# A change to a kernel

A Trainium2 kernel in Tile. Each change is traced through the code before it is run; then its result is given, and at the end why.

## The inputs

From the reference program:

~~~python
kernel_name = 'mk_adaln_attn_ffn_d2_seqx_r4_9a46e1'
~~~

The reference program's inputs, by name, type and shape:

~~~text
x: float32 [8, 512, 256]
cond_512: float32 [8, 128]
itok_BxS_0_999: int32 [8, 512]
itok_BxS_0_4: int32 [8, 512]
cond_64: float32 [8, 64]
fside_Bx32_0: float32 [8, 32]
mask_BxS_ik0: int32 [8, 512]
L0_cond_k_aff_w: float32 [256, 128]
L0_cond_k_aff_b: float32 [256]
L0_cond_k_w: float32 [256, 256]
L0_cond_k_b: float32 [256]
L0_cond_o_aff_w: float32 [256, 128]
L0_cond_o_aff_b: float32 [256]
L0_cond_o_w: float32 [256, 256]
L0_cond_o_b: float32 [256]
L0_attn_w_qkv: float32 [768, 256]
L0_attn_b_qkv: float32 [768]
L0_attn_w1_write: float32 [64, 256]
L0_attn_w2_write: float32 [64, 256]
L0_attn_w1_read: float32 [64, 256]
L0_attn_w2_read: float32 [64, 256]
L0_attn_w_out: float32 [256, 256]
L0_attn_b_out: float32 [256]
L0_attn_decay_logits: float32 [16]
L0_attn_bias_scale: float32 [16]
L0_cond2_pw_g: float32 [250, 256]
L0_cond2_pw_b: float32 [250, 256]
L0_cond2_cp_g: float32 [5, 256]
L0_cond2_cp_b: float32 [5, 256]
L0_cond2_tm_g: float32 [5, 256]
L0_cond2_tm_b: float32 [5, 256]
L0_cond2_ms_g: float32 [3, 256]
L0_cond2_ms_b: float32 [3, 256]
L0_cond2_mem_W1: float32 [128, 256]
L0_cond2_mem_b1: float32 [256]
L0_cond2_mem_W2: float32 [256, 256]
L0_cond2_mem_b2: float32 [256]
L0_cond2_mem_g: float32 [256]
L0_cond2_mem_be: float32 [256]
L0_cond2_noi_W1: float32 [64, 256]
L0_cond2_noi_b1: float32 [256]
L0_cond2_noi_W2: float32 [256, 256]
L0_cond2_noi_b2: float32 [256]
L0_cond2_noi_g: float32 [256]
L0_cond2_noi_be: float32 [256]
L0_cond2_res_W1: float32 [32, 256]
L0_cond2_res_b1: float32 [256]
L0_cond2_res_W2: float32 [256, 256]
L0_cond2_res_b2: float32 [256]
L0_cond2_res_g: float32 [256]
L0_cond2_res_be: float32 [256]
L0_cond2_int_W1: float32 [1536, 256]
L0_cond2_int_b1: float32 [256]
L0_cond2_int_W2: float32 [256, 256]
L0_cond2_int_b2: float32 [256]
L0_cond2_int_g: float32 [256]
L0_cond2_int_be: float32 [256]
L0_cond2_aw: float32 [6]
L0_ffn_Wr: float32 [256, 8]
L0_ffn_br: float32 [8]
L0_ffn_W1: float32 [8, 256, 1024]
L0_ffn_b1: float32 [8, 1024]
L0_ffn_W2: float32 [8, 1024, 256]
L0_ffn_b2: float32 [8, 256]
L1_cond_down_project: float32 [256, 64]
L1_cond_down_gamma: float32 [128, 64]
L1_cond_down_beta: float32 [128, 64]
L1_cond_up_project: float32 [64, 256]
L1_cond_up_gamma: float32 [128, 256]
L1_cond_up_beta: float32 [128, 256]
L1_attn_Wq: float32 [256, 256]
L1_attn_bq: float32 [256]
L1_attn_Wk: float32 [256, 256]
L1_attn_bk: float32 [256]
L1_attn_Wv: float32 [256, 256]
L1_attn_bv: float32 [256]
L1_attn_Wo: float32 [256, 256]
L1_attn_bo: float32 [256]
L1_attn_orf: float32 [64, 16]
L1_cond2_W_dec: float32 [128, 7710]
L1_cond2_b_dec: float32 [7710]
L1_cond2_V: float32 [30, 256]
L1_ffn_weight_q: int8 [256, 256]
L1_ffn_weight_scale: float32 [256]
L1_ffn_bias: float32 [256]
~~~

## The kernel

This version passes the check below. Parts that the changes do not touch are left out, as marked.

~~~python
import itertools
from contextlib import ExitStack
import numpy as np
import concourse.bass as bass
import concourse.tile as tile
from concourse import mybir
from concourse._compat import with_exitstack
from concourse.masks import make_identity
F32 = mybir.dt.float32
BF16 = mybir.dt.bfloat16
I32 = mybir.dt.int32
I8 = mybir.dt.int8
# ... lines 13 to 15 left out
P = 128
NB = 8
S = 512
NT = 4
D = 256
H = 16
DH = 16
# ... lines 23 to 33 left out
def tile_kernel(ctx: ExitStack, tc: tile.TileContext, t, out):
# ... lines 35 to 37 left out
    def pool(ctx, name, bufs=1, side="left", space=None):
# ... lines 39 to 42 left out
    def pin(ins):
        if pinned[0] is not None:
            tc.add_manual_dep(ins.ins, pinned[0].ins.name,
# ... lines 46 to 48 left out
        pinned[0] = ins
# ... lines 50 to 84 left out
    def stage_a1(ctx):
        cp = pool(ctx, "a1c")
        wk = pool(ctx, "a1w", 2)
        xp = pool(ctx, "a1x", 1, "right")
# ... lines 89 to 93 left out
            return ps_mm.tile([P, 512], F32, tag="mm", name=name)
# ... lines 95 to 107 left out
        dlp = load(xp, "dlp", [P, 4])
        bsp = load(xp, "bsp", [P, 4])
        dl = bc(cp, "dl", H)
        eps8 = cp.tile([P, 1], F32, tag="eps8", name="eps8")
        nc.vector.memset(eps8, 1e-8)
        def style(nm, aff, affb, wT):
# ... lines 114 to 119 left out
            yield st
# ... lines 121 to 132 left out
            yield dm
# ... lines 134 to 147 left out
        raw = xp.tile([P, H, 64], F32, tag="raw", name="raw")
        nc.vector.tensor_copy(raw.rearrange("p h n -> p (h n)"), eq[:, 16:17].to_broadcast([P, H * 64]))
# ... lines 150 to 179 left out
        class Cond:
            def __init__(self, b):
                self.b = b
                self.T, self.Tb, self.Vt, self.mx, self.C, self.E = {}, {}, {}, {}, {}, {}
            def load(self):
                b = self.b
                self.xT = load_xT(b) if b else xT0
                self.wm = scaled(b, "wm", kwT, st_k) if b else wm0
            def keys(self, oc):
                b = self.b
                if oc == 0:
                    self.kxF = xp.tile([P, 2, S], F32, tag="big", bufs=2, name=f"kxF{b}")
                ps = mm("kx_ps")
                for c in range(2):
                    pmm(ps, self.wm[:, c, oc * P:(oc + 1) * P], self.xT[:, c], start=c == 0, stop=c == 1)
                nc.scalar.activation(self.kxF[:, oc], ps, AF.Identity, bias=kb[:, oc:oc + 1], scale=dmk[:, oc, b:b + 1])
                if oc == 1:
                    kxd = dr.tile([D, S], F32, tag="kxd", name=f"kxd{b}")
                    ond = self.ond = dr.tile([D, S], F32, tag="ond", name=f"ond{b}")
                    nc.sync.dma_start(out=rows(kxd, 2), in_=self.kxF)
                    self.kxv = kxd.rearrange("(h d) s -> d h s", d=DH)
                    self.onv = ond.rearrange("(h d) s -> d h s", d=DH)
            def raws(self, u):
                for j in range(NT):
                    lo = j * P + u * 64
                    nc.sync.dma_start(out=raw[g16[j]], in_=self.kxv[:, :, lo:lo + 64])
            def spread(self, u):
                T = self.T[u] = xp.tile([P, 2 * NSL, 64], F32, tag="T", bufs=2, name="T")
                Tb = self.Tb[u] = xp.tile([P, 2 * NSL, 64], BF16, tag="Tb", bufs=1, name="Tb")
                nc.scalar.copy(T.rearrange("p g (h t) -> p g h t", t=4), rawv)
                nc.gpsimd.tensor_copy(Tb, T)
            def turned(self, u):
                T = self.T[u]
                Vt = self.Vt[u] = xp.tile([P, NSL, P], F32, tag="Vt", bufs=2, name="Vt")
                for half in range(2):
                    ps = mm("Vt_ps")
                    for i in range(4):
                        ptr(ps[:, i * P:(i + 1) * P], T[:, (half * 4 + i) * 2:(half * 4 + i) * 2 + 2].rearrange("p g r -> p (g r)"), ident)
                    nc.scalar.copy(Vt[:, half * 4:half * 4 + 4].rearrange("p s e -> p (s e)"), ps)
            def gram(self, ps, M, js):
                for sl in range(NSL):
                    for a in range(2):
                        for j in js:
                            m = M[g16[j], 2 * sl + a]
                            pmm(ps[j][h64[a], sl * 64:(sl + 1) * 64], m, m, start=False, stop=sl == NSL - 1)
            def largest(self, u, js):
                if js[0] == 0:
                    self.mx[u] = xp.tile([P, NT, NSL], F32, tag="kmx", bufs=2, name="kmx")
                mx = self.mx[u]
                ps = {j: ps_qk.tile([P, S], F32, tag="qk", name="ks_b") for j in js}
                for j in js:
                    pmm(ps[j], othLf[g32[j]], othRf[g32[j]], start=True, stop=False)
                self.gram(ps, self.Tb[u], js)
                for j in js:
                    nc.vector.tensor_reduce(mx[:, j], ps[j].rearrange("p (s q) -> p s q", q=64), AX.X, ALU.max)
                if js[0] == 2:
                    nc.vector.tensor_scalar(nmk[:, :, 8:8 + NSL], mx, -1.0, None, ALU.mult)
            def shift(self, u):
                pst = ps_mm.tile([P, S], BF16, tag="mm", name="nmk_t")[:, :P]
                ptr(pst, nmk.rearrange("p j e -> p (j e)"), identb)
                MT = xp.tile([P, P], BF16, tag="MT", bufs=2, name="MT")
                nc.scalar.copy(MT, pst)
                C = self.C[u] = []
                for a in range(2):
                    c = xp.tile([P, NSL, 64], BF16, tag=f"C{a}", bufs=1, name=f"C{a}")
                    nc.gpsimd.tensor_tensor(c, pick, MT[:, h64[a]].unsqueeze(1).to_broadcast([P, NSL, 64]), ALU.mult)
                    C.append(c.rearrange("p s q -> p (s q)"))
            def weights(self, u, js):
                ps = {j: ps_qk.tile([P, S], F32, tag="qk", name="ks_f") for j in js}
                for a in range(2):
                    for j in js:
                        pmm(ps[j][h64[a]], bothf[g32[j]], self.C[u][a][g32[j]], start=True, stop=False)
# ... lines 252 to 258 stand in the diff
                on, Vt, E = self.on, self.Vt[u], self.E
                ps = mm("ko_ps")
                for sl in range(NSL):
                    for j in range(NT):
                        pmm(ps[g32[j], sl * 64:(sl + 1) * 64], Vt[h64[a], sl, g32[j]],
                            E[j][h64[a], sl * 64:(sl + 1) * 64], start=sl == 0, stop=sl == NSL - 1)
                z = xp.tile([P, S], F32, tag="z", bufs=1, name="z")
                nc.vector.transpose(z, ps)
                zv = z.rearrange("p (n x) -> p n x", x=32)
                rz = xp.tile([P, 16], F32, tag="rz", bufs=2, name="rz")
                nc.vector.reciprocal(rz, zv[:, :, 16])
                nc.vector.tensor_tensor(zv[:, :, 0:DH], zv[:, :, 0:DH],
                                        rz.unsqueeze(2).to_broadcast([P, 16, DH]), ALU.mult)
                z2 = xp.tile([P, S], F32, tag="z2", bufs=1, name="z2")
                nc.vector.transpose(z2, z)
                nc.gpsimd.tensor_copy(on.rearrange("p h (s a t) -> p s a h t", a=2, t=4)[:, :, a],
                                      z2.rearrange("p (s h t) -> p s h t", s=NSL, t=4))
                if a == 1:
                    for j in range(NT):
                        lo = j * P + u * 64
                        nc.sync.dma_start(out=self.onv[:, :, lo:lo + 64], in_=on[g16[j]])
            def back(self):
                b = self.b
                self.oT = xp.tile([P, 2, S], F32, tag="big", bufs=2, name=f"oT{b}")
                nc.sync.dma_start(out=self.oT, in_=rows(self.ond, 2))
                self.wo = scaled(b, "wo", owT, st_o)
            def result(self, oc):
                b = self.b
                ps = mm("y_ps")
                for c in range(2):
                    pmm(ps, self.wo[:, c, oc * P:(oc + 1) * P], self.oT[:, c], start=c == 0, stop=c == 1)
                nc.vector.tensor_scalar(ys[b % 2][:, oc, 1:1 + S], ps, dmo[:, oc, b:b + 1],
                                        ob[:, oc:oc + 1], ALU.mult, ALU.add)
        L, R = (0, 1), (2, 3)
        conds = {}
        def cond(b):
            if b not in conds:
                conds[b] = Cond(b)
            return conds[b]
        c0, c1 = cond(0), cond(1)
        c0.load()
        c0.keys(0)
        c0.keys(1)
        c0.raws(0)
        c1.load()
        c1.keys(0)
        c1.keys(1)
        wB = load(xp, "wvl", [P, 2, 512], rows(t["wvl"], 2))
        bv = bc(cp, "bv", D)
        wqp = load(xp, "wqp", [P, 2, 512], rows(t["wqp"], 2))
        wkp = load(xp, "wkp", [P, 2, 512], rows(t["wkp"], 2))
        bqp = load(xp, "bqp", [P, 4])
        bkp = load(xp, "bkp", [P, 4])
        bout = bc(cp, "bout", D)
        wout = load(cp, "wout", [P, 2, D], rows(t["wout"], 2))
        for i, nm in enumerate(("pid", "cid", "mid")):
            nc.sync.dma_start(out=ids[:, i], in_=t[nm])
        nc.vector.tensor_scalar(ids[:, 1], ids[:, 1], NMS, None, ALU.mult)
        nc.vector.tensor_tensor(ids[:, 1], ids[:, 1], ids[:, 2], ALU.add)
        nc.vector.tensor_scalar(bqp, bqp, DH ** -0.5, None, ALU.mult)
        def ln_sigmoid(name, l, n):
            o = cp.tile([P, n], F32, tag=name, name=name)
            sp = wk.tile([P, H], F32, tag="sp", name="sp")[:, :n]
            nc.scalar.activation(sp, l, AF.Abs)
            nc.scalar.activation(sp, sp, AF.Exp, scale=-1.0)
            nc.scalar.activation(sp, sp, AF.Ln, bias=1.0)
# ... lines 325 to 332 stand in the diff
            for lo, hi, v in spans:
                nc.vector.memset(m[:, :, lo:hi], v)
            mf = m.rearrange("p g e -> p (g e)")
            nc.vector.tensor_tensor(mf, mf, ident, ALU.mult)
            o = cp.tile([P, 1], F32, tag=name, name=name)
            nc.vector.tensor_reduce(o, mf, AX.X, ALU.add)
            return o
# ... lines 340 to 369 stand in the diff
            nc.gpsimd.memset(sl, 0.0)
            lines.append(sl)
        vones = []
        for i in range(2):
            v1 = cp.tile([P, NT, H, 32], F32, tag=f"v1_{i}", name=f"v1_{i}")
            nc.gpsimd.memset(v1, 0.0)
            nc.gpsimd.memset(v1[:, :, :, 16:17], 1.0)
            vones.append(v1)
        above = cp.tile([P, NT * P], BF16, tag="above", name="above")
        nc.gpsimd.memset(above, 0.0)
        nc.gpsimd.affine_select(above.rearrange("p (q k) -> p q k", k=P), above.rearrange("p (q k) -> p q k", k=P),
                                pattern=[[0, NT], [-1, P]], compare_op=ALU.is_ge, fill=-1e30,
                                base=0, channel_multiplier=1)
        onesb = cp.tile([P, P], BF16, tag="onesb", name="onesb")
        nc.vector.memset(onesb, 1.0)
        nmaxs = []
        for i in range(2):
            nm = cp.tile([P, NT, 4, 32], BF16, tag=f"nm{i}", name=f"nm{i}")
            nc.gpsimd.memset(nm, 0.0)
            nmaxs.append(nm)
        maxs = []
        for i in range(2):
            mx = cp.tile([P, 4, 16], F32, tag=f"mx{i}", name=f"mx{i}")
            nc.gpsimd.memset(mx, -3e38)
            maxs.append(mx)
        def points(b):
            y = ys[b % 2]
            v1 = vones[b % 2]
            pts = xp.tile([P, 2, NT * 2 * H, 4], F32, tag="big", bufs=2, name="pts")
            for j in range(NT):
                lo = 1 + j * P
                psb = mm("vl_ps")
                for c in range(2):
                    pmm(psb[:, :448], y[:, c, lo:lo + P], wB[:, c, :448], start=c == 0, stop=c == 1)
                for c in range(2):
                    pmm(psb[:, 448:], y[:, c, lo - 1:lo - 1 + P], wB[:, c, 448:], start=c == 0, stop=c == 1)
                nc.vector.tensor_tensor(v1[:, j, :, 0:DH],
                                        psb[:, :D].rearrange("p (h d) -> p h d", d=DH),
                                        bv.rearrange("p (h d) -> p h d", d=DH), ALU.add)
                nc.scalar.copy(pts[:, :, j * 2 * H:(j + 1) * 2 * H],
                               psb[:, D:].rearrange("p (a h d) -> p a h d", a=2, d=4))
                if j < NT - 1:
                    yield
            p2, p1 = pts[:, 0], pts[:, 1]
            NL = NT * 2 * H
            L = xp.tile([P, NL, 6], F32, tag="L", name="L", bufs=1)
            M = xp.tile([P, H * 64], F32, tag="on", name="M", bufs=1)[:, :NL * 6].rearrange("p (n e) -> p n e", e=6)
            def products(eng, o, u, v, part):
                if part == 0:
                    eng.tensor_tensor(o[:, :, 0:3], u[:, :, 0:1].to_broadcast([P, NL, 3]), v[:, :, 1:4], ALU.mult)
                else:
                    eng.tensor_tensor(o[:, :, 3:5], u[:, :, 1:2].to_broadcast([P, NL, 2]), v[:, :, 2:4], ALU.mult)
                    eng.tensor_tensor(o[:, :, 5:6], u[:, :, 2:3], v[:, :, 3:4], ALU.mult)
            for part in range(2):
                products(nc.gpsimd, L, p1, p2, part)
            products(nc.vector, M, p2, p1, 0)
            yield
            products(nc.vector, M, p2, p1, 1)
            yield
            nc.vector.tensor_tensor(L, L, M, ALU.subtract)
            nc.gpsimd.tensor_tensor(M, L, L, ALU.mult)
            yield
            nrm = xp.tile([P, NL], F32, tag="nrm", name="nrm", bufs=1)
            nc.vector.tensor_reduce(nrm, M, AX.X, ALU.add)
            yield
            nc.scalar.activation(nrm, nrm, AF.Sqrt)
            nc.vector.tensor_scalar(nrm, nrm, 1e-12, None, ALU.max)
            nc.vector.reciprocal(nrm, nrm)
            units[b] = L.rearrange("p (t h) e -> p t h e", t=NT), nrm.rearrange("p (t h) -> p t h", t=NT)
            yield
        def tables(b, g):
            y = ys[b % 2]
            L, nrm = units[b]
# ... lines 443 to 446 left out
            for w, q in ((wqp, True), (wkp, False)):
                sl = lines[0 if q else 1]
                hs = slice((0 if q else H) + g * 4, (0 if q else H) + g * 4 + 4)
                for j in range(NT):
                    l6 = L[:, j, hs]
# ... lines 452 to 459 left out
                if q:
                    nc.scalar.activation(qt0, ps, AF.Identity, bias=bqp[:, g:g + 1], scale=sq[:, g:g + 1])
                    for dst, src, n in ((0, 1, 2), (3, 3, 1)):
                        nc.gpsimd.tensor_tensor(
                            qts[:, dst * P:(dst + n) * P].rearrange("p (j q) -> p j q", q=P),
                            qt0[:, src * P:(src + n) * P].rearrange("p (j q) -> p j q", q=P),
                            fq[:, g].unsqueeze(1).to_broadcast([P, n, P]), ALU.mult)
                    nc.scalar.activation(qts[:, 2 * P:3 * P], qts[:, 3 * P:], AF.Copy, scale=far[:, g:g + 1])
                else:
                    nc.vector.scalar_tensor_tensor(
                        kts.rearrange("p (j k) -> p j k", k=P), ps.rearrange("p (j k) -> p j k", k=P),
                        bkp[:, g:g + 1], fk[:, g].unsqueeze(1).to_broadcast([P, NT, P]), ALU.add, ALU.mult)
                    nc.scalar.activation(ktc, ps, AF.Copy, scale=isline)
                    nc.scalar.activation(kt1, kts[:, 0:P], AF.Copy, scale=far[:, g:g + 1])
                yield
# ... lines 475 to 519 left out
                ps = ps_mm.tile([P, S], BF16, tag="mm", name="nm_t")
# ... lines 521 to 533 left out
        class Heads:
# ... lines 535 to 537 left out
            def incidence(self, gs):
                qt0, qts, ktc, kts, kt1 = self.tabs
                for g in gs:
                    self.d[g] = ps_sd.tile([P, S], F32, tag="sd", name="sd")
                return [[((self.d[g][:, tl(k)], ktc[r32[g], tl(k)], qt0[r32[g], tl(k)]),
                          dict(start=k == 0, stop=k == 3)) for g in gs] for k in range(NT)]
            def decay(self, gs):
                for g in gs:
                    d3 = self.d[g].rearrange("p (k q) -> p k q", q=P)
                    nc.vector.tensor_tensor(d3, d3, wt[:, self.hg * 4 + g].unsqueeze(1).to_broadcast([P, NT, P]),
                                            ALU.mult)
            def scores(self, gs):
                qt0, qts, ktc, kts, kt1 = self.tabs
                kw = dict(skip_group_check=True, start=False)
                return [[((self.d[g], onesb[r32[g]], self.mt[r32[g]]), dict(stop=False, **kw)) for g in gs]] + \
                    [[((self.d[g][:, tl(k)], kts[r16[g], tl(k)], qt0[r16[g], tl(k)]), dict(stop=k == 3, **kw))
                      for g in gs] for k in range(NT)]
            def weights(self, gs):
                for g in gs:
                    e = self.ed[g] = wk.tile([P, NT, P], F32, tag="ed", name="ed", bufs=6)
                    nc.scalar.activation(e.rearrange("p k q -> p (k q)"), self.d.pop(g), AF.Exp)
                    zeroed.append(nc.gpsimd.affine_select(
                        e, e, pattern=[[0, NT], [1, P]], compare_op=ALU.is_ge, fill=0.0, base=0,
                        channel_multiplier=-1))
            def left(self, gs, part):
                qt0, qts, ktc, kts, kt1 = self.tabs
                mt = self.mt
                o = self.o = {g: ps_qk.tile([P, S], F32, tag="qk", name=f"o{part}") for g in gs}
                if part == 0:
                    return [
                        [((o[g][:, 0:3 * P], onesb[r32[g]], mt[r32[g], P:]), dict(start=True, stop=False)) for g in gs],
                        [((o[g][:, 0:P], kts[r32[g], 0:P], qts[r32[g], 0:P]), dict(start=False, stop=False)) for g in gs],
                        [((o[g][:, P:3 * P], kt1[r32[g], :], qts[r32[g], P:3 * P]), dict(start=False, stop=True)) for g in gs]]
                return [
                    [((o[g][:, 0:2 * P], onesb[r32[g]], mt[r32[g], 2 * P:]), dict(start=True, stop=False)) for g in gs],
                    [((o[g][:, 2 * P:3 * P], onesb[r32[g]], mt[r32[g], 3 * P:]), dict(start=False, stop=False)) for g in gs],
                    [((o[g][:, 0:2 * P], kts[r32[g], P:2 * P], qts[r32[g], P:3 * P]), dict(start=False, stop=False)) for g in gs],
                    [((o[g][:, 2 * P:3 * P], kts[r32[g], 2 * P:3 * P], qts[r32[g], 3 * P:]), dict(start=False, stop=True)) for g in gs]]
            def left_weights(self, gs, part):
                for g in gs:
                    e = self.eo[g, part] = wk.tile([P, 3 * P], F32, tag="eo", name="eo", bufs=10)
                    nc.scalar.activation(e, self.o[g][:, :3 * P], AF.Exp)
            def values(self):
                v1 = vones[self.b % 2]
                av = ps_qk.tile([P, S], F32, tag="qk", name="av")
                ed, eo = self.ed, self.eo
                for k, lo, hi, src, first, last in (
                        (0, 0, 1, lambda g: ed[g][:, 0], True, False),
                        (1, 1, 2, lambda g: ed[g][:, 1], False, False),
                        (2, 2, 3, lambda g: ed[g][:, 2], False, False),
                        (3, 3, 4, lambda g: ed[g][:, 3], False, False),
                        (0, 1, 4, lambda g: eo[g, 0], False, False),
                        (1, 2, 4, lambda g: eo[g, 1][:, 0:2 * P], False, False),
                        (2, 3, 4, lambda g: eo[g, 1][:, 2 * P:], False, True)):
                    for g in range(4):
                        pmm(av[r32[g], lo * P:hi * P], v1[:, k, self.hg * 4 + g], src(g), start=first, stop=last)
                self.avs = wk.tile([P, S], F32, tag="avs", name="avs", bufs=1)
                nc.vector.tensor_copy(self.avs, av)
            def gather(self):
                AO, hg = self.AO, self.hg
                pst = mm("av_t")
                for j in range(NT):
                    ptr(pst[:, j * P:(j + 1) * P], self.avs[:, j * P:(j + 1) * P], ident)
                pv4 = pst.rearrange("p (j g e) -> p j g e", j=NT, g=4)
                rd = wk.tile([P, NT, 4], F32, tag="rd", name="rd")
                nc.vector.reciprocal(rd, pv4[:, :, :, 16])
                nc.vector.tensor_tensor(
                    AO[:, :, hg * 64:(hg + 1) * 64].rearrange("p j (g d) -> p j g d", g=4),
                    pv4[:, :, :, 0:DH], rd.unsqueeze(3).to_broadcast([P, NT, 4, DH]), ALU.mult)
        def residual(b):
            xr = wk.tile([P, NT, D], F32, tag="xr", name=f"xr{b}", bufs=1)
            nc.sync.dma_start(out=xr, in_=rows(t["x"], NTILE)[:, b * NT:(b + 1) * NT])
            for j in range(NT):
                nc.gpsimd.tensor_tensor(xr[:, j], xr[:, j], bout, ALU.add)
            return xr
        def finish(b, AO, xr):
            aT = wk.tile([P, 2, S], F32, tag="aT", name="aT", bufs=1)
            for c in range(2):
                ps = mm("ao_t")
                for j in range(NT):
                    ptr(ps[:, j * P:(j + 1) * P], AO[:, j, c * P:(c + 1) * P], ident)
                nc.scalar.copy(aT[:, c], ps)
            yield
            for j in range(NT):
                ps = mm("out_ps")
                for c in range(2):
                    pmm(ps[:, :D], aT[:, c, j * P:(j + 1) * P], wout[:, c], start=c == 0, stop=c == 1)
                nc.vector.tensor_tensor(xr[:, j], xr[:, j], ps[:, :D], ALU.add)
                if j == 1:
                    yield
            stored.append(nc.sync.dma_start(out=rows(x1d[b], NT), in_=xr))
            yield
        def states():
            nc.sync.dma_start(out=aw, in_=t["aw"].partition_broadcast(P))
            names = ("mem", "noi", "res")
            rows_in = (128, 64, 32)
            small = xp.tile([P, S], F32, tag="z", bufs=1, name="small")
            cols = lambda lo, k: small[:, lo:lo + k * NB].rearrange("p (k b) -> p k b", b=NB)
            sv, hid, hex_, vT = cols(0, 3), cols(64, 6), cols(128, 6), cols(192, 6)
            w1 = xp.tile([P, 4, D], F32, tag="Vt", name="mw1", bufs=2)
            vec = [raw.rearrange("p h n -> p (h n)")[:NB].rearrange("p (i f) -> p i f", f=D),
                   xp.tile([P, 4, D], F32, tag="on", bufs=1, name="mvec")[:NB],
                   xp.tile([P, 4, D], F32, tag="T", bufs=2, name="mvec")[:NB]]
            b1 = xp.tile([P, 6], F32, tag="mb1", name="mb1", bufs=1)
            nc.sync.dma_start(out=b1, in_=t["mlp_b1"].rearrange("p u c -> p (u c)"))
            ib1 = xp.tile([P, 2], F32, tag="ib1", name="ib1", bufs=1)
            nc.sync.dma_start(out=ib1, in_=t["int_b1"])
            w2 = []
            for u, (nm, k, src) in enumerate(zip(names, rows_in, ("sT", "c64T", "fsT"))):
                nc.sync.dma_start(out=sv[:k, u], in_=t[src])
                nc.sync.dma_start(out=w1[:k, u], in_=t[nm + "_W1"])
                w = xp.tile([P, 2, D], F32, tag="kE", bufs=4, name="mw2_" + nm)
                nc.sync.dma_start(out=w, in_=rows(t[nm + "_W2"], 2))
                w2.append(w)
                for i, q in enumerate(("_b2", "_g", "_be")):
                    nc.sync.dma_start(out=vec[u][:, i], in_=t[nm + q].partition_broadcast(NB))
            iwa = xp.tile([P, 4, D], F32, tag="T", bufs=2, name="iwa")
            iwb = xp.tile([P, 4, D], F32, tag="Vt", bufs=2, name="iwb")
            nc.sync.dma_start(out=iwa, in_=rows(t["int_W1"], 12)[:, 4:8])
            nc.sync.dma_start(out=iwb[:, 0:2], in_=rows(t["int_W1"], 12)[:, 8:10])
            for _ in range(6):
                yield
            am = xp.tile([P, 1], F32, tag="am", name="am", bufs=1)
            nc.vector.tensor_reduce(am, aw, AX.X, ALU.max)
            nc.vector.tensor_scalar(aw, aw, am, None, ALU.subtract)
            nc.scalar.activation(aw, aw, AF.Exp)
            ps = mm("mh_ps")
            for u, k in enumerate(rows_in):
                for c in range(2):
                    q = 2 * u + c
                    pmm(ps[:, q * NB:(q + 1) * NB], w1[:k, u, c * P:(c + 1) * P], sv[:k, u], start=True, stop=True)
            nc.vector.tensor_tensor(hid, ps[:, :6 * NB].rearrange("p (q b) -> p q b", b=NB),
                                    b1.unsqueeze(2).to_broadcast([P, 6, NB]), ALU.add)
            nc.scalar.activation(hex_, hid, AF.Exp, scale=-1.0)
            yield
            nc.vector.tensor_reduce(am, aw, AX.X, ALU.add)
            nc.vector.reciprocal(am, am)
            nc.vector.tensor_scalar(aw, aw, am, None, ALU.mult)
            nc.vector.tensor_scalar(hex_, hex_, 1.0, None, ALU.add)
            nc.vector.reciprocal(hex_, hex_)
            nc.vector.tensor_tensor(hid, hid, hex_, ALU.mult)
            nc.gpsimd.tensor_scalar(iwa[:, 0:2], iwa[:, 0:2], aw[:, 2:3], None, ALU.mult)
            nc.gpsimd.tensor_scalar(iwa[:, 2:4], iwa[:, 2:4], aw[:, 3:4], None, ALU.mult)
            nc.gpsimd.tensor_scalar(iwb[:, 0:2], iwb[:, 0:2], aw[:, 4:5], None, ALU.mult)
            yield
            for us in ((0, 1), (2,)):
                ps = mm("mo_ps")
                for i, u in enumerate(us):
                    for c in range(2):
                        pmm(ps[:NB, i * D:(i + 1) * D], hid[:, 2 * u + c], w2[u][:, c], start=c == 0, stop=c == 1)
                for i, u in enumerate(us):
                    nc.vector.tensor_tensor(vec[u][:, 0], vec[u][:, 0], ps[:NB, i * D:(i + 1) * D], ALU.add)
            yield
            stat = layernorm_stats(wk, [vec[u][:, 0] for u in range(3)], NB)
            for u in range(3):
                nc.vector.tensor_scalar(vec[u][:, 0], vec[u][:, 0], *stat[u], ALU.subtract, ALU.mult)
                nc.vector.tensor_tensor(vec[u][:, 0], vec[u][:, 0], vec[u][:, 1], ALU.mult)
                nc.vector.tensor_tensor(vec[u][:, 0], vec[u][:, 0], vec[u][:, 2], ALU.add)
            yield
            yield
            ps = mm("mt_ps")
            for q in range(6):
                ptr(ps[:, q * NB:(q + 1) * NB], vec[q // 2][:, 0, (q % 2) * P:(q % 2 + 1) * P], ident[:NB, :NB])
            nc.vector.tensor_copy(vT.rearrange("p q b -> p (q b)"), ps[:, :6 * NB])
            yield
            ps = mm("bi_ps")
            for fc in range(2):
                for q in range(6):
                    w = (iwa[:, q] if q < 4 else iwb[:, q - 4])
                    pmm(ps[:, fc * NB:(fc + 1) * NB], w[:, fc * P:(fc + 1) * P], vT[:, q], start=q == 0, stop=q == 5)
            for fc in range(2):
                nc.vector.tensor_scalar(biasT[:, fc], ps[:, fc * NB:(fc + 1) * NB], ib1[:, fc:fc + 1], None, ALU.add)
            yield
        A, B = (0, 1), (2, 3)
        units, tabs = {}, {}
        steps = [(b, g) for b in range(NB) for g in range(4)]
        def take(gen, n=1):
# ... lines 715 to 720 stand in the diff
            c.spread(u)
            if k + 1 < len(order):
                order[k + 1][0].raws(order[k + 1][1])
            c.largest(u, L)
            c.largest(u, R)
            c.turned(u)
        front(0)
        c0.shift(0)
        for k in range(4):
            c, u = order[k]
            if k + 1 < 4:
                front(k + 1)
            c.weights(u, L)
# ... lines 734 to 739 stand in the diff
                take(point)
            c.out(u, 0)
            if k == 3:
                take(point)
            c.out(u, 1)
            if k == 1:
                c0.back()
            if k == 2:
                c0.result(0)
                c0.result(1)
        take(point, 99)
        cond(2).load()
        cond(2).keys(0)
        for st_ in steps[:2]:
            take(tables(*st_), 99)
        state = states()
        shift = RowShift(0, tabs[steps[0]])
        for gs in (A, B):
            shift.first(gs)
            shift.second(gs)
        mt = shift.done()
        none = iter(())
        last = done = None
        point = end = none
        def places(b, g):
            n = cond(b + 2) if b + 2 < NB else None
            m = cond(b + 3) if b + 3 < NB else None
            y = cond(b + 1) if b + 1 < NB else None
            out = [[] for _ in range(6)]
            def put(k, of, *calls):
                if of is not None:
                    out[k].extend(calls)
            of_n = lambda name, *a: (lambda: getattr(n, name)(*a))
            of_m = lambda name, *a: (lambda: getattr(m, name)(*a))
            of_y = lambda name, *a: (lambda: getattr(y, name)(*a))
            pt = lambda: take(point)
            fin = lambda: take(end)
            st = lambda: take(state)
            if g == 0:
                put(0, n, of_n("keys", 1), of_n("raws", 0))
                put(0, y, of_y("back"))
                put(2, y, of_y("result", 0))
                put(3, y, of_y("result", 1))
                put(4, y, pt)
                put(5, y, pt)
                put(5, n, of_n("spread", 0), of_n("raws", 1))
            elif g == 1:
                put(0, y, pt)
                out[0].append(fin)
                put(1, y, pt)
                put(2, n, of_n("largest", 0, L), of_n("turned", 0))
                put(2, y, pt)
                put(3, n, of_n("largest", 0, R))
                put(3, y, pt)
                out[4].append(fin)
                put(4, y, pt)
                put(5, n, of_n("shift", 0), of_n("spread", 1))
                out[5].append(fin)
                put(5, y, pt)
            elif g == 2:
                put(0, n, of_n("weights", 0, L))
                put(1, n, of_n("weights", 0, R))
                put(2, n, of_n("out", 0, 0))
                put(3, n, of_n("out", 0, 1))
                put(4, n, of_n("largest", 1, L), of_n("largest", 1, R))
                put(5, n, of_n("turned", 1), of_n("shift", 1))
            else:
                put(0, n, of_n("weights", 1, L))
                put(1, n, of_n("weights", 1, R))
                put(2, n, of_n("out", 1, 0))
                put(3, n, of_n("out", 1, 1))
                put(4, m, of_m("load"))
                put(5, m, of_m("keys", 0))
            if n is None:
                for k in range(6):
                    out[k].append(st)
            return out
        for i, (b, g) in enumerate(steps):
            if g == 0:
                AO = wk.tile([P, NT, D], F32, tag="AO", name=f"AO{b}")
                point = points(b + 1) if b + 1 < NB else none
            h = Heads(b, g, tabs.pop((b, g)), AO, mt)
            if g == 3:
                h.xr = residual(b)
            table = tables(*steps[i + 2]) if i + 2 < len(steps) else none
            shift = RowShift((g + 1) % 4, tabs[steps[i + 1]]) if i + 1 < len(steps) else None
            due = places(b, g)
            def place(k):
                for call in due[k]:
                    call()
            together(h.incidence(A), last.left(B, 0) if last else ())
            h.decay(A)
            if last:
                last.left_weights(B, 0)
            take(table)
            if shift:
                shift.first(A)
            place(0)
            together(h.scores(A), last.left(B, 1) if last else ())
            if last:
                last.left_weights(B, 1)
            h.weights(A)
            if shift:
                shift.second(A)
            place(1)
            if last:
                last.values()
            if shift:
                shift.first(B)
            place(2)
            together(h.incidence(B), h.left(A, 0))
            h.decay(B)
            h.left_weights(A, 0)
            if shift:
                shift.second(B)
            take(table)
            together(h.scores(B), h.left(A, 1))
            h.left_weights(A, 1)
            h.weights(B)
            mt = shift.done() if shift else None
            place(3)
            if last:
                last.gather()
                if last.hg == 3:
                    end = finish(last.b, last.AO, last.xr)
            place(4)
            place(5)
            last = h
        for part in range(2):
            together(last.left(B, part))
            last.left_weights(B, part)
        last.values()
        last.gather()
        take(end, 9)
        take(finish(last.b, last.AO, last.xr), 9)
        take(state, 99)
    with ExitStack() as sub:
        stage_a1(sub)
    glob = pool(ctx, "glob2", 1, "right")
    xres = glob.tile([P, NTILE, D], F32, tag="xres", name="xres")
    def load_x(b):
        nc.sync.dma_start(out=xres[:, b * NT:(b + 1) * NT], in_=rows(x1d[b], NT))
    gates = glob.tile([P, 2, NTILE], F32, tag="gates", name="gates")
    yrow = glob.tile([P, 2, NTILE], I32, tag="yrow", name="yrow")
# ... lines 884 to 891 left out
    def stage_a2(ctx):
        gp = pool(ctx, "a2g", 4, "right")
        up = pool(ctx, "a2u", 2, "right")
        cp = pool(ctx, "a2c")
# ... lines 896 to 903 left out
        def gather(u):
            got[u] = [[gp.tile([P, w, D], F32, tag=f"g{k}", name=f"g{k}_{n}") for k, w in enumerate((2, 6))]
                      for n in (2 * u, 2 * u + 1)]
            for k, nm in enumerate(("tab_pw", "tab_cm")):
                for i in U2:
                    n = 2 * u + i
                    yield nc.gpsimd.indirect_dma_start(
# ... lines 911 to 913 left out
        for ins, after in zip(itertools.chain(gather(0), gather(1)), zeroed[-9:-1]):
            tc.add_manual_dep(ins.ins, after.ins.name,
# ... lines 916 to 929 left out
        with tc.issue_after(stored[-1].ins):
# ... lines 931 to 936 left out
        for i, u in ((2, 5), (4, 0), (6, 1)):
            nc.scalar.activation(wx[:, i:i + 2], wx[:, i:i + 2], AF.Copy, scale=aw[:, u:u + 1])
        wch = [wx[:, i] for i in range(8)]
        w8 = cp.tile([P, NE], F32, tag="w8", name="w8")
        nc.gpsimd.iota(w8, pattern=[[-1, NE]], base=NE, channel_multiplier=0,
# ... lines 942 to 945 left out
        nc.gpsimd.affine_select(tri, ones, pattern=[[1, P]], compare_op=ALU.is_gt, fill=0.0,
                                base=0, channel_multiplier=-1)
        NS = NE * CAP
        slot = cp.tile([P, NS], F32, tag="slot", name="slot")
        nc.gpsimd.iota(slot, pattern=[[1, NS]], base=1, channel_multiplier=0,
# ... lines 951 to 1025 left out
        def places(b):
# ... lines 1027 to 1041 left out
            nc.vector.tensor_scalar(keep[:, :, ts], q, float(CAP), None, ALU.is_lt)
            nc.vector.tensor_scalar(q, q, float(CAP - 1), None, ALU.min)
            nc.vector.tensor_scalar(r, e, -float(CAP), float(NE * CAP), ALU.mult, ALU.add)
            nc.vector.tensor_tensor(yrow[:, :, ts], r, q, ALU.add)
            nc.vector.tensor_scalar(sd, e, -float(CAP), float(NE * CAP + 1), ALU.mult, ALU.add)
# ... lines 1047 to 1062 left out
        def normalize(us, rs, nm, gathers=None):
            for a, u in enumerate(us):
                xh, hh, tt, ss = ([up.tile([P, D], F32, tag=f"{q}{i}", name=f"{q}{i}") for i in U2]
                                  for q in ("xh", "hh", "tt", "ss"))
                for i in U2:
                    k = 2 * a + i
                    nc.scalar.activation(xh[i], xres[:, 2 * u + i], AF.Identity, scale=rs[:, k:k + 1], bias=nm[:, k:k + 1])
                    gcm = got[u][i][1]
                    for o, q in ((tt, 2), (ss, 4)):
                        tc.keep_in_program_order(nc.gpsimd.tensor_tensor(o[i], xh[i], gcm[:, q], ALU.mult))
                        tc.keep_in_program_order(nc.gpsimd.tensor_tensor(o[i], o[i], gcm[:, q + 1], ALU.add))
                        if gathers:
                            tc.keep_in_program_order(next(gathers))
# ... lines 1076 to 1165 left out
        nc.scalar.activation(ex, ex, AF.Exp)
        nc.scalar.activation(top[:, 1], top[:, 1], AF.Exp)
# ... lines 1168 to 1176 left out
    def fetch(b, i):
# ... lines 1178 to 1181 left out
        tc.keep_in_program_order(nc.gpsimd.indirect_dma_start(
            yq[n, k], None, ysc[b][:, :], bass.IndirectOffsetOnAxis(ap=yrow[:, k, n:n + 1], axis=0)))
    seen = cr.tile([P, 1], F32, tag="seen", name="seen")
    def fetch_after(x, *which):
        tc.keep_in_program_order(nc.gpsimd.tensor_copy(seen[:x.shape[0]], x[:, 0:1]))
        for b, i in which:
            fetch(b, i)
    def load_c():
# ... lines 1190 to 1196 left out
        wo = load(cr, "WoT", [P, 2, D], rows(t["WoT"], 2))
# ... lines 1198 to 1203 left out
        for h in range(8):
            nc.sync.dma_start(out=bd[h * DH:(h + 1) * DH, h % 2], in_=t["orfT"])
# ... lines 1206 to 1273 left out
    def stage_c(ctx):
        cp = pool(ctx, "cc")
# ... lines 1276 to 1282 left out
        dgb, ugb, dp, up, wq, wk_, wv, wo, bq, bk, bv, bo, bd = consts
# ... lines 1284 to 1295 left out
        nc.gpsimd.affine_select(bn8, bn8, pattern=[[-DH, 8], [0, 64]], compare_op=ALU.is_ge,
                                fill=0.0, base=0, channel_multiplier=1)
        nc.gpsimd.affine_select(bn8, bn8, pattern=[[DH, 8], [0, 64]], compare_op=ALU.is_ge,
                                fill=0.0, base=DH - 1, channel_multiplier=-1)
# ... lines 1300 to 1320 left out
        def combine(b, js=range(NT)):
            for n in (b * NT + j for j in js):
                for k in range(2):
                    tc.keep_in_program_order(nc.vector.scalar_tensor_tensor(
                        xres[:, n], yq.pop((n, k)), gates[:, k, n:n + 1], xres[:, n], ALU.mult, ALU.add))
        class Front:
# ... lines 1327 to 1361 left out
            def project(self, nm):
                w, bias = (wq, bq) if nm == "q" else (wk_, bk)
                u = wk.tile([P, 2, S], F32, tag=nm + "T", name=nm + "T")
                u2 = wk.tile([P, 2, S], F32, tag=nm + "T2", name=nm + "T2")
                for fc in range(2):
# ... lines 1367 to 1370 left out
                    tc.keep_in_program_order(nc.gpsimd.tensor_tensor(u2[:, fc], u[:, fc], u[:, fc], ALU.mult))
# ... lines 1372 to 1383 left out
            def kfeatures(self, c):
# ... lines 1385 to 1394 left out
                for r in range(4):
                    kfr = self.kf[:, c, r].rearrange("p j m -> p (j m)")
                    nc.scalar.activation(kfr, ps[r], AF.Exp)
                    nc.vector.tensor_scalar(kfr, kfr, 1e-6, None, ALU.add)
            def qfeatures(self, c):
# ... lines 1400 to 1408 left out
                for r in range(4):
                    nc.scalar.activation(qf[:, 4 * c + r], ps[r], AF.Exp)
# ... lines 1411 to 1435 left out
            def attend(self):
                for j in range(NT):
                    n = self.b * NT + j
                    tc.keep_in_program_order(nc.gpsimd.tensor_tensor(xres[:, n], xres[:, n], bo, ALU.add))
                    if j % 2 == 0:
                        fetch(self.b + 2, 4 + j // 2)
                at = self.at = wk.tile([P, 2, S], F32, tag="at", name="at")
# ... lines 1443 to 1465 left out
        class Ffn:
# ... lines 1467 to 1502 left out
            def acc(self, j):
# ... lines 1504 to 1509 left out
                tc.keep_in_program_order(nc.gpsimd.tensor_tensor(xres[:, n], xres[:, n], fb, ALU.add))
                tc.keep_in_program_order(nc.gpsimd.tensor_tensor(r, r, xres[:, n], ALU.add))
# ... lines 1512 to 1577 left out
def pack(i):
# ... lines 1579 to 1592 left out
    def slots(a):
        o = np.zeros(a.shape[:-1] + (H, 32), np.float32)
        o[..., :DH] = a.reshape(a.shape[:-1] + (H, DH))
        return o.reshape(a.shape[:-1] + (H * 32,))
# ... lines 1597 to 1599 left out
    for q, n in (("dlp", "decay_logits"), ("bsp", "bias_scale")):
# ... lines 1601 to 1604 left out
    d["wout"], d["bout"] = f(i[p + "w_out"].T), i[p + "b_out"]
    d["dl"] = i[p + "decay_logits"]
# ... lines 1607 to 1611 left out
    cp, ms = cat("cp_g", "cp_b", "tm_g", "tm_b"), cat("ms_g", "ms_b")
# ... lines 1613 to 1657 left out
~~~

## The check

Each version is built for the chip and then run in the instruction-level simulator with its race detector on. The run must end, and the outputs must be finite and agree with the reference within bounds. A version can fail by a data race, a semaphore race, a deadlock, NaN or inf, wrong values, a read of memory that it has not written, or a refusal by the build. The simulator fills memory that was never written with NaN and refuses most reads of bytes that still belong to an earlier tile. Tile gives a tile its slot at its first write; tiles of one tag take their slots in the order in which the code first writes them, while other ready work may be reordered; a deadlock over slots is found when the kernel is built.

## Change 1, to the kernel above

~~~diff
--- before.py
+++ after.py
@@ -252,7 +252,7 @@
                 self.gram(ps, self.T[u], js)
                 for j in js:
                     self.E[j] = xp.tile([P, S], F32, tag="kE", bufs=4, name="kE")
-                    nc.scalar.activation(self.E[j], ps[j], AF.Exp, scale=DH ** -0.5)
+                    self.latest = nc.scalar.activation(self.E[j], ps[j], AF.Exp, scale=DH ** -0.5)
             def out(self, u, a):
                 if a == 0:
                     self.on = xp.tile([P, H * 64], F32, tag="on", bufs=1, name="on").rearrange("p (h n) -> p h n", h=H)
@@ -325,8 +325,6 @@
             nc.vector.tensor_scalar(o, l, 0.0, None, ALU.min)
             nc.vector.tensor_tensor(o, o, sp, ALU.subtract)
             return o
-        lnd = ln_sigmoid("lnd", dl, H)
-        lnp = ln_sigmoid("lnp", dlp, 4)
         def by_row(name, spans):
             m = wk.tile([P, 4, 32], F32, tag="byrow", name="byrow")
             nc.vector.memset(m, 0.0)
@@ -340,30 +338,37 @@
         isline = by_row("isline", [(16, 22, 1.0)])
         sgn = by_row("sgn", [(16, 22, 1.0), (17, 18, -1.0), (20, 21, -1.0)])
         isq = by_row("isq", [(0, 16, DH ** -0.5)])
-        sq = cp.tile([P, 4], F32, tag="sq", name="sq")
-        nc.vector.tensor_scalar(sq, bsp, sgn, isq, ALU.mult, ALU.add)
-        nc.vector.tensor_scalar(lnp, lnp, isline, None, ALU.mult)
         fq = xp.tile([P, 4, P], F32, tag="fq", name="fq")
         fk = xp.tile([P, 4, P], F32, tag="fk", name="fk")
+        sq = cp.tile([P, 4], F32, tag="sq", name="sq")
+        far = cp.tile([P, 4], F32, tag="far", name="far")
+        wt = cp.tile([P, H, P], F32, tag="wt", name="wt")
         ramp = xp.tile([P, H * 64], F32, tag="on", name="ramp", bufs=1)[:, :2 * P].rearrange("p (a q) -> p a q", a=2)
         nc.gpsimd.iota(ramp[:, 0], pattern=[[1, P]], base=0, channel_multiplier=0,
                        allow_small_or_imprecise_dtypes=True)
         nc.gpsimd.iota(ramp[:, 1], pattern=[[-1, P]], base=P, channel_multiplier=0,
                        allow_small_or_imprecise_dtypes=True)
-        for g in range(4):
-            nc.scalar.activation(fq[:, g], ramp[:, 0], AF.Exp, scale=lnp[:, g:g + 1])
-            nc.scalar.activation(fk[:, g], ramp[:, 1], AF.Exp, scale=lnp[:, g:g + 1])
-        far = cp.tile([P, 4], F32, tag="far", name="far")
-        nc.scalar.activation(far, lnp, AF.Exp, scale=float(P))
         dif = xp.tile([P, S], F32, tag="z", name="dif", bufs=1)[:, :P]
         nc.gpsimd.iota(dif, pattern=[[1, P]], base=0, channel_multiplier=-1,
                        allow_small_or_imprecise_dtypes=True)
         nc.vector.tensor_scalar(dif, dif, 0.0, None, ALU.max)
-        wt = cp.tile([P, H, P], F32, tag="wt", name="wt")
-        for h in range(H):
-            nc.scalar.activation(wt[:, h], dif, AF.Exp, scale=lnd[:, h:h + 1])
-        nc.gpsimd.affine_select(wt, wt, pattern=[[0, H], [1, P]], compare_op=ALU.is_gt,
-                                fill=0.0, base=0, channel_multiplier=-1)
+        def decays():
+            lnd = ln_sigmoid("lnd", dl, H)
+            lnp = ln_sigmoid("lnp", dlp, 4)
+            nc.vector.tensor_scalar(sq, bsp, sgn, isq, ALU.mult, ALU.add)
+            nc.vector.tensor_scalar(lnp, lnp, isline, None, ALU.mult)
+            for g in range(4):
+                nc.scalar.activation(fq[:, g], ramp[:, 0], AF.Exp, scale=lnp[:, g:g + 1])
+                nc.scalar.activation(fk[:, g], ramp[:, 1], AF.Exp, scale=lnp[:, g:g + 1])
+            nc.scalar.activation(far, lnp, AF.Exp, scale=float(P))
+            yield
+            for h in range(H):
+                nc.scalar.activation(wt[:, h], dif, AF.Exp, scale=lnd[:, h:h + 1])
+                if h == 7:
+                    yield
+            nc.gpsimd.affine_select(wt, wt, pattern=[[0, H], [1, P]], compare_op=ALU.is_gt,
+                                    fill=0.0, base=0, channel_multiplier=-1)
+            yield
         lines = []
         for i in range(2):
             sl = xp.tile([P, NT, 4, 32], F32, tag=f"ln{i}", name=f"ln{i}")
@@ -715,6 +720,7 @@
             for _ in range(n):
                 next(gen, None)
         order = [(c0, 0), (c0, 1), (c1, 0), (c1, 1)]
+        decay = decays()
         point = points(0)
         def front(k):
             c, u = order[k]
@@ -734,6 +740,8 @@
             if k == 3:
                 take(point)
             c.weights(u, R)
+            with tc.issue_after(c.latest.ins):
+                take(decay)
             if k + 1 < 4:
                 order[k + 1][0].shift(order[k + 1][1])
             if k == 3:
~~~

### Trace

1. The hunks, in order.
 - Hunk 1: `weights` keeps its Exp instruction in `self.latest`. After the loop over `js` this is the last one, and the call for R overwrites the one for L.
 - Hunk 2: the calls that make `lnd` and `lnp` (tags `sp`, `lnd`, `lnp`) leave straight-line code.
 - Hunk 3: `sq`, `far`, `wt` are created earlier. Their writes and those of `fq`, `fk` move into the generator `decays()`, in three parts. `ramp` (tag `on`, bufs=1) and `dif` (tag `z`, bufs=1) are still written where they were, but are read inside the generator.
 - Hunk 4: `decay = decays()` creates the generator and runs nothing.
 - Hunk 5: after `c.weights(u, R)`, `take(decay)` runs under `tc.issue_after(c.latest.ins)`, once per k.

2. Does each part of the generator run, and when? `take` calls `next(gen, None)` once.
 - k=0: `ln_sigmoid` twice, `sq`, `lnp`, four pairs of `fq`/`fk`, `far`, first yield.
 - k=1: `wt[:, 0]` to `wt[:, 7]`, yield at h == 7.
 - k=2: `wt[:, 8]` to `wt[:, 15]`, the `affine_select`, yield.
 - k=3: the generator ends.
 All 16 heads are written. The first readers of `fq`, `fk`, `sq`, `far` are in `tables(*st_)`, after the loop. The first reader of `wt` outside the generator is `Heads.decay`, later still. No read precedes its write in trace order, so Tile records each as read after write.

3. Are the names and operands good? `c.latest` exists because `c.weights(u, R)` has just set it on the same `c`. The local `decay` differs from the method `Heads.decay`, which is reached through `h.`. The closures `lnd` and `lnp` are local to `decays`, and no printed line outside reads them. The operands are those of the old instructions: SBUF tiles and [P,1] scales on ScalarE, and an SBUF `affine_select` on GpSimd. Nothing there is illegal.

4. `sp` comes from `wk` with 2 buffers, and `ln_sigmoid` uses one per call, each dead after its subtract. `sgn`, `isq`, `isline` are [P,1] tiles in `cp` with their own tags, so they stay alive until k=0. `dl`, `dlp`, `bsp` also have their own tags on the printed lines. This closes.

5. Does `ramp` survive until its reads? Its slot is tag `on`, bufs=1. The next printed tile of that tag is `self.on`, created in `out(u, 0)` and first written by the GpSimd copy there. For k=0 the trace order is `weights(0, R)`, part one of `decays` (the last read of `ramp`), `shift`, `out(0, 0)`. The readers are tied after the last Exp of `weights` at k=0, and that Exp needs nothing from `self.on`. So `ramp` is released and `self.on` follows it. No cycle here.

6. Does `dif` survive in the same way? Its slot is tag `z`, bufs=1. The next tile of that tag is written by `nc.vector.transpose(z, ps)` in `out(u, 0)` at k=0. The reads of `dif` are `nc.scalar.activation(wt[:, h], dif, ...)`: h=0..7 at k=1 and h=8..15 at k=2. So the slot is wanted at k=0 while its old tile is read until k=2. A tile's release depends on all its accessors, so the first `z` of `out` waits for `wt[:, 15]`.

7. Can the scheduler simply pull the 16 activations forward? Their data (`dif`, `lnd`) would be ready early. But `issue_after` puts an edge from `c.latest` to each ScalarE instruction traced in the block. For h=8..15 that is the last Exp of `weights` at k=2 (E[3]). The question becomes whether that Exp can run without any `z`.

8. The Exp's slot: `E[j]` has tag `kE`, bufs=4, and each k writes four. At k=2 the E tiles take the slots of k=1's, which `out` at k=1 reads in the matmuls for a=0 and a=1. Those matmuls must therefore have run, each into a fresh `mm("ko_ps")` bank. Likewise k=1's E tiles need both `ko_ps` groups of k=0.

9. Who frees a `ko_ps` bank? Its only reader is `nc.vector.transpose(z, ps)`. With `z` withheld the banks stay occupied. The tiles of tag `mm` around here, in code order:
 - k=0: `out(0,0)`, `out(0,1)`: 2 held.
 - k=1: `front(2)` calls `turned`, which takes two `Vt_ps`; then the `nmk_t` of `shift` (same tag `mm`); then `out(1,0)`, `out(1,1)`: 4 held.
 - k=2: `front(3)` calls `turned`, another two `Vt_ps`, before `weights` at k=2.
 With two `mm` buffers the stop is already at `front(2)`'s `Vt_ps`. With three, `out(1,0)` takes the last and `out(1,1)` finds none, so k=2's E tiles never get slots. Four would let `out(1,1)` run.

10. How many `mm` banks can there be? The pool line is left out. PSUM has 8 banks, and a PSUM tile is padded to one. `largest` and `weights` hold two `qk` tiles at once, `left` holds two, and `incidence` holds two `sd` tiles. So `mm` has at most 8 − 2 − 2 = 4, and fewer if `qk` or `sd` has more than its minimum.

11. With exactly four, does the chain still close? `front(3)`'s `turned` would want a fifth bank. Step 9 lists it before `weights` at k=2, but `weights` itself takes only `qk` tiles, so slots alone do not force that order. The helper `pin` adds a manual dependency from each instruction to the previous pinned one. If `pmm` and `ptr` use it, as their names suggest, the TensorE stream keeps code order and `turned` must precede `weights`. Their bodies are left out. So four banks close the cycle with pinning and may escape without it; three or two close it either way.

12. The cycle written out: `z` of k=0 waits for the release of `dif`. That waits for `wt[:, 8..15]`, which waits by `issue_after` for `latest` of k=2. That waits for E slots (and pinned matmuls), hence for `mm` banks. The `mm` banks wait for the transpose into `z` of k=0. Each link is a wait at schedule time. The old code read `dif` before the loop and had no such edge.

13. The remaining places. Part one on ScalarE delays `shift(1)` by some activations and changes no data. `affine_select` on `wt` follows all 16 writes by tracked dependency. `fq` and `fk` are only created earlier; a slot is taken at first write and their tags appear once. Could the fault instead be a read of `dif` after `z` overwrote it? No: a release waits for all accessors, so the slot cannot be handed over early and stale data is not the form it takes.

14. Weighing: the fault is a slot cycle on tag `z`. It does not depend on run-time order, only on the `mm` bank count and pinning, and nearly every possible layout closes it. No race or value fault ranks before it, since the build has to place the slots first. The forecast is that the build reports a deadlock over the slot that `dif` still holds when `z` of `out(0, 0)` needs it.

Verdict before the run: it deadlocks (chance of passing: 6 in 100).

### Result

The version deadlocked.

~~~text
DeadlockException: Deadlock detected!
Tile wo1_1725 (needed by I-1726, InstTensorScalarPtr from kernel.py::139) is waiting for a slot of tag 'wo' of pool 'a1x' (bufs=1); all of that tag's slots are held by wo0_998.
Tile wm3_3223 (needed by I-3224, InstTensorScalarPtr from kernel.py::139) is waiting for a slot of tag 'wm' of pool 'a1x' (bufs=1); all of that tag's slots are held by wm2_1509.
Tile xr1_4464 (needed by I-4465, InstDMACopy from kernel.py::614) is waiting for a slot of tag 'xr' of pool 'a1w' (bufs=1); all of that tag's slots are held by xr0_2793.
Tile z_657 (needed by I-658, InstStreamTranspose from kernel.py::266) is waiting for a slot of tag 'z' (without tag= or offset=, a tile's tag is its name) of pool 'a1x' (bufs=1); all of that tag's slots are held by dif_272.
Tile Vt_ps_797 (needed by I-798, InstMatmult from kernel.py::53) is waiting for a slot of tag 'mm' of pool 'a1mm' (bufs=2); all of that tag's slots are held by ko_ps_624, ko_ps_665.
Tile T_1001 (needed by I-1003, InstTensorCopy from kernel.py::209) is waiting for a slot of tag 'T' (without tag= or offset=, a tile's tag is its name) of pool 'a1x' (bufs=2); all of that tag's slots are held by T_407, T_710.
If the tiles on a line above must be live at the same time, raise bufs= for their tag or give some of them another tag.
  line 1663, in kernel: build(nc, arrays, out)
  line 1655, in build: with tile.TileContext(nc) as tc:
~~~

## Trying a fix

Steps 6 and 12 found this fault: z_657 waits for the slot of dif_272, and Vt_ps_797 finds both mm banks (bufs=2) held by ko_ps_624 and ko_ps_665. The repair here keeps the differences outside tag z; head 15 of wt can hold them without more space.

~~~diff
--- before.py
+++ after.py
@@ -349,5 +349,5 @@
         nc.gpsimd.iota(ramp[:, 1], pattern=[[-1, P]], base=P, channel_multiplier=0,
                        allow_small_or_imprecise_dtypes=True)
-        dif = xp.tile([P, S], F32, tag="z", name="dif", bufs=1)[:, :P]
+        dif = wt[:, H - 1]
         nc.gpsimd.iota(dif, pattern=[[1, P]], base=0, channel_multiplier=-1,
                        allow_small_or_imprecise_dtypes=True)
~~~

Tag z is then free when the transpose of out(0, 0) wants it, so the ko_ps banks drain. The SBUF total does not grow. Heads 0 to 14 read the differences before head 15 overwrites them in place elementwise, and the select follows by tracked dependency. The ramp slot is last read at k=0, before self.on. The remaining risk is an issue_after edge or a slot in left-out code that closes a second cycle. Chance of passing: 88 in 100.

The patched version passed the check.

The run confirms that moving the differences out of tag `z` lets the build place every slot, and that the in-place write of head 15 passes; the patched version was not run on a chip. The patch cures the fault for the check. It gives up no part of the change: head 15 already came last on ScalarE. `ramp` still shares tag `on` with `self.on`, which holds while its reads stay at k=0.

## Why change 1 failed

The deciding rule is that a tile's slot is freed only after all its accessors, and that, as the check says, same-tag tiles are first written in code order. So, where no other slot of the tag is free (here bufs=1), a reader deferred past the next tile of its tag must not wait, by data, slot or `issue_after`, on anything that tile has to release. Before the change the reads of `dif` were traced ahead of the loop, under no `issue_after` edge.

On a chip. The build stops while the instructions are being ordered, so no program exists and nothing reaches a chip.

The trace in hindsight. The forecast was right. Steps 6 to 9 decided it.

Step 1, "`sq`, `far`, `wt` are created earlier": `sq` is now created later, after `fq` and `fk`. Step 13, "`fq` and `fk` are only created earlier": their lines are unmoved context. Neither bears on the cause.

Steps 10 and 11 rested on the left-out pool line and the partly unseen `pmm`, `ptr` and `pin`. The message settles the bank doubt with `(bufs=2)`, the case in which step 9 stops at `front(2)`'s `Vt_ps`. It also lists `T_407` as held. By the order of the names that is the `T` of k=1, whose last readers in code order are the matmuls of the k=1 `weights`, so these were not all placed. That pinning holds them behind the `Vt_ps` of `front(2)` is likely, but `pmm` and `ptr` are left out. The two-bank cycle closes without it. The patched version keeps the deferred reads and their `issue_after` edges, and it passes once `dif` leaves tag `z`.

To carry over. When a tile's reads are moved into a deferred generator, find the next tile of its tag in code order that finds no other slot free (with bufs=1, simply the next one) and check that nothing the delayed reads wait for, `issue_after` edges included, depends on that tile getting the slot.
